# Threshold search, expert gather/scatter indexing and final normalisation reworked in a hand-synchronised post-LN attention and mixture-of-experts layer

A Trainium2 kernel in raw Bass, reviewed for correctness before it was run.

## The reference

~~~python
import numpy as np
import jax
import jax.numpy as jnp
def _softmax(x, axis=-1):
    return jax.nn.softmax(x, axis=axis)
def _gelu(x):
    return jax.nn.gelu(x, approximate=True)
def _silu(x):
    return jax.nn.silu(x)
def _sigmoid(x):
    return jax.nn.sigmoid(x)
def _layernorm(x, axis=-1, eps=1e-05):
    m = jnp.mean(x, axis=axis, keepdims=True)
    v = jnp.var(x, axis=axis, keepdims=True)
    return (x - m) / jnp.sqrt(v + eps)
def _scatter_add(tgt, idx, src, axis=0):
    return tgt.at[idx].add(src)
def _segment_sum(src, seg, n):
    return jax.ops.segment_sum(src, seg, n)
kernel_name = 'mk_seq_postln_d1_jaxref_r8_02c4b4'
def setup_inputs(seed: int=0):
    np.random.seed(seed)
    _w = jnp.asarray
    def _L0_attn_setup():
        import jax, jax.numpy as jnp
        import numpy as np
        DIM = 128
        HEADS = 16
        DIM_HEAD = DIM // HEADS
        LATENT = DIM // 4
        SCALE = DIM_HEAD ** (-0.5)
        key = jax.random.key(seed)
        ks = jax.random.split(key, 8)
        B, S = (2, 256)
        init = lambda k, shape, fan_in: jax.random.normal(k, shape, jnp.float32) * fan_in ** (-0.5)
        return {'x': jax.random.normal(ks[0], (B, S, DIM), jnp.float32), 'Wq': init(ks[1], (DIM, DIM), DIM), 'bq': jnp.zeros((DIM,), jnp.float32), 'Wl': init(ks[2], (DIM, LATENT), DIM), 'bl': jnp.zeros((LATENT,), jnp.float32), 'Wk': init(ks[3], (LATENT, DIM), LATENT), 'bk': jnp.zeros((DIM,), jnp.float32), 'Wv': init(ks[4], (LATENT, DIM), LATENT), 'bv': jnp.zeros((DIM,), jnp.float32), 'Wo': init(ks[5], (DIM, DIM), DIM), 'bo': jnp.zeros((DIM,), jnp.float32)}
    _L0_attn_in = _L0_attn_setup()
    def _L0_ffn_setup():
        import jax, jax.numpy as jnp
        import numpy as np
        B, L, H, E, FF, C = (4, 256, 128, 8, 512, 2)
        key = jax.random.key(seed)
        ks = jax.random.split(key, 6)
        s = 0.02
        return {'x': jax.random.normal(ks[0], (B, L, H), dtype=jnp.float32), 'Wg': jax.random.normal(ks[1], (H, E), dtype=jnp.float32) * s, 'W1': jax.random.normal(ks[2], (E, H, FF), dtype=jnp.float32) * s, 'b1': jnp.zeros((E, FF), dtype=jnp.float32), 'W2': jax.random.normal(ks[3], (E, FF, H), dtype=jnp.float32) * s, 'b2': jnp.zeros((E, H), dtype=jnp.float32)}
    _L0_ffn_in = _L0_ffn_setup()
    _d = {'L0_attn_x': _L0_attn_in['x'], 'L0_attn_Wq': _L0_attn_in['Wq'], 'L0_attn_bq': _L0_attn_in['bq'], 'L0_attn_Wl': _L0_attn_in['Wl'], 'L0_attn_bl': _L0_attn_in['bl'], 'L0_attn_Wk': _L0_attn_in['Wk'], 'L0_attn_bk': _L0_attn_in['bk'], 'L0_attn_Wv': _L0_attn_in['Wv'], 'L0_attn_bv': _L0_attn_in['bv'], 'L0_attn_Wo': _L0_attn_in['Wo'], 'L0_attn_bo': _L0_attn_in['bo'], 'L0_ffn_Wg': _L0_ffn_in['Wg'], 'L0_ffn_W1': _L0_ffn_in['W1'], 'L0_ffn_b1': _L0_ffn_in['b1'], 'L0_ffn_W2': _L0_ffn_in['W2'], 'L0_ffn_b2': _L0_ffn_in['b2']}
    _x0 = _d['L0_attn_x']
    _d['L0_attn_x'] = jax.random.normal(jax.random.fold_in(jax.random.key(seed), 1), (16, 256, 128), dtype=_x0.dtype)
    del _x0
    return _d
def reference(L0_attn_x, L0_attn_Wq, L0_attn_bq, L0_attn_Wl, L0_attn_bl, L0_attn_Wk, L0_attn_bk, L0_attn_Wv, L0_attn_bv, L0_attn_Wo, L0_attn_bo, L0_ffn_Wg, L0_ffn_W1, L0_ffn_b1, L0_ffn_W2, L0_ffn_b2):
    def _L0_attn_ref(x, Wq, bq, Wl, bl, Wk, bk, Wv, bv, Wo, bo):
        import jax, jax.numpy as jnp
        import numpy as np
        DIM = 128
        HEADS = 16
        DIM_HEAD = DIM // HEADS
        LATENT = DIM // 4
        SCALE = DIM_HEAD ** (-0.5)
        B, S, D = x.shape
        H, Dh = (HEADS, DIM_HEAD)
        q = (x @ Wq + bq).reshape(B, S, H, Dh)
        latent = x @ Wl + bl
        k = (latent @ Wk + bk).reshape(B, S, H, Dh)
        v = (latent @ Wv + bv).reshape(B, S, H, Dh)
        scores = jnp.einsum('bihd,bjhd->bhij', q, k) * SCALE
        attn = jax.nn.softmax(scores, axis=-1)
        out = jnp.einsum('bhij,bjhd->bihd', attn, v).reshape(B, S, D)
        out = out @ Wo + bo
        return out
    def _L0_ffn_ref(x, Wg, W1, b1, W2, b2):
        import jax, jax.numpy as jnp
        import numpy as np
        B, L, H, E, FF, C = (4, 256, 128, 8, 512, 2)
        b, l, h = x.shape
        e = Wg.shape[1]
        n = b * l
        k = min(max(int(n * C / e), 1), n)
        xt = x.reshape(n, h)
        S = jax.nn.sigmoid(xt @ Wg).T
        G, I = jax.lax.top_k(S, k)
        ex = xt[I]
        hid = jax.nn.gelu(jnp.einsum('ekh,ehf->ekf', ex, W1) + b1[:, None, :], approximate=False)
        out = (jnp.einsum('ekf,efh->ekh', hid, W2) + b2[:, None, :]) * G[..., None]
        new_x = jnp.zeros_like(xt).at[I.reshape(-1)].add(out.reshape(-1, h))
        return new_x.reshape(b, l, h)
    x = L0_attn_x
    x = _layernorm(x + _L0_attn_ref(x, L0_attn_Wq, L0_attn_bq, L0_attn_Wl, L0_attn_bl, L0_attn_Wk, L0_attn_bk, L0_attn_Wv, L0_attn_bv, L0_attn_Wo, L0_attn_bo), axis=-1)
    x = _layernorm(x + _L0_ffn_ref(x, L0_ffn_Wg, L0_ffn_W1, L0_ffn_b1, L0_ffn_W2, L0_ffn_b2), axis=-1)
    return x
_drawn_inputs = setup_inputs
def setup_inputs(seed=0):
    import zlib
    import numpy as np
    out = dict(_drawn_inputs(seed))
    spreads = {'L0_attn_bq': (0.0, 0.436),
     'L0_attn_bl': (0.0, 0.1),
     'L0_attn_bk': (0.0, 0.8),
     'L0_attn_bv': (0.0, 0.1),
     'L0_attn_bo': (0.0, 0.1),
     'L0_ffn_b1': (0.0, 0.427),
     'L0_ffn_b2': (0.0, 0.1)}
    factors = {}
    for name, (base, spread) in spreads.items():
        noise = np.random.default_rng([zlib.crc32(name.encode()), seed]).standard_normal(out[name].shape)
        drawn = base * np.exp(spread * noise) if base else spread * noise
        out[name] = jnp.asarray(drawn.astype(out[name].dtype))
    for name, factor in factors.items():
        out[name] = (out[name] * factor).astype(out[name].dtype)
    return out
~~~

## The kernel before

This version passed the check below.

Parts that the change does not touch are left out, as marked.

~~~python
from contextlib import ExitStack
import concourse.bass as bass
from concourse import mybir
P = 128
ALU = mybir.AluOpType
ACT = mybir.ActivationFunctionType
AX = mybir.AxisListType.X
F32 = mybir.dt.float32
F32R = mybir.dt.float32r
BF16 = mybir.dt.bfloat16
F16 = mybir.dt.float16
I32 = mybir.dt.int32
U32 = mybir.dt.uint32
BATCHES, SEQ, D = 16, 256, 128
HEADS, DH, LATENT = 16, 8, 32
EXPERTS, FF = 8, 512
TOKENS = BATCHES * SEQ
CAPACITY = TOKENS * 2 // EXPERTS
TILES = TOKENS // P
PAIRS = BATCHES // 2
NPART = TILES * EXPERTS
SCALE = DH ** -0.5
EPS = 1e-5
NR = NG = 4
TERMS = 3
GATED = D + EXPERTS
CHUNKS = CAPACITY // P
SEARCH_STEPS = 12
FBLK = FF // P
ID_BASE = TOKENS // 2
PREP_AT = {0: "xT", 2: "latent", 3: "k", 4: "q", 6: "v"}
MAX_AT = {1: "max3", 5: "max0", 9: "max1", 13: "max2"}
TAIL_AT = {7: "norm0", 8: "norm1", 10: "oT", 11: "y", 14: "xcT", 15: "logits"}
# ... lines 34 to 41 left out
PROLOGUE = [j for j in PREP_AT.values()] + ["max0", "max1", "max2"]
FIRST = [half_jobs(True, True, True, False), half_jobs(False, True, True, True)]
MIDDLE = [half_jobs(True, True, True, True), half_jobs(False, True, True, True)]
LAST = [half_jobs(False, True, True, True), half_jobs(False, True, False, True)]
N_FIRST, N_MIDDLE, N_LAST = (sum(len(h) for h in b) for b in (FIRST, MIDDLE, LAST))
BASE_FIRST = len(PROLOGUE)
BASE_MIDDLE = BASE_FIRST + N_FIRST
BASE_LAST = BASE_MIDDLE + (PAIRS - 2) * N_MIDDLE
BASE_END = BASE_LAST + N_LAST
class Half:
    def __init__(self, n, side, first=False, last=False):
        self.n, self.side, self.b = n, side, 2 * n + side
        self.prep = side == 0 and not last
# ... lines 55 to 68 left out
    def number_in_side_0(self, job):
        return self.pair_base + [j for _, j in self.pair_jobs].index(job)
def passed(engine, waits):
    engine.sem_inc(waits, 1)
def run_pairs(engine, body):
# ... lines 74 to 80 left out
def post_ln_layer(nc, x, Wq, bq, Wl, bl, Wk, bk, Wv, bv, Wo, bo, Wg, W1, b1, W2, b2, out):
    with ExitStack() as ctx:
        def sb(name, shape, dt=F32):
            return ctx.enter_context(nc.sbuf_tensor(name, shape, dt))
        def psum(name, shape):
            return ctx.enter_context(nc.psum_tensor(name, shape, F32))
        def sem(name):
            return ctx.enter_context(nc.semaphore(name))
        q_split = nc.dram_tensor("q_split", [BATCHES, NR, TERMS, DH, NG, SEQ], F32, kind="Internal").ap()
        k_split = nc.dram_tensor("k_split", [BATCHES, NR, TERMS, DH, NG, SEQ], F32, kind="Internal").ap()
        x1_table = nc.dram_tensor("x1_table", [TOKENS, GATED], F32, kind="Internal").ap()
        summed = nc.dram_tensor("summed", [TOKENS, D], F32, kind="Internal").ap()
        token_list = nc.dram_tensor("token_list", [EXPERTS, CAPACITY], U32, kind="Internal").ap()
# ... lines 94 to 147 left out
        den_done, stats_done, mv_done = sem("den_done"), sem("stats_done"), sem("mv_done")
        pool_waits, act_waits, dve_waits = sem("pool_waits"), sem("act_waits"), sem("dve_waits")
        shift_ones, indices_set, own, own_loop = sem("shift_ones"), sem("indices_set"), sem("own"), sem("own_loop")
        var_kept, centred, xc_kept = sem("var_kept"), sem("centred"), sem("xc_kept")
        lg = sb("lg", [P, TILES, EXPERTS])
        lgT = sb("lgT", [P, 2 * P])
        abs_col, abs_row, bound = sb("abs_col", [P, 1]), sb("abs_row", [1, 1]), sb("bound", [1, 1])
        steps3, lo, thr = sb("steps3", [P, 3]), sb("lo", [P, 1]), sb("thr", [P, 3])
        one23 = sb("one23", [P, 3])
        counts = sb("counts", [P, 3])
        above, n_above = sb("above", [P, 3]), sb("n_above", [P, 1])
        lo_hi, bounds = sb("lo_hi", [P, 2, EXPERTS]), sb("bounds", [P, 2, EXPERTS])
        hi_col = sb("hi_col", [P, 1])
        part_i, col_i = sb("part_i", [P, 2], I32), sb("col_i", [P, 2, P], I32)
        part_f = sb("part_f", [P, 2])
# ... lines 163 to 173 left out
        token_i, token_id = sb("token_i", [P, TILES], I32), sb("token_id", [P, TILES])
        hot_a = probs[:].bitcast(F16).rearrange("p a b -> p (a b)").rearrange("p (t e s) -> p t e s", t=TILES, e=EXPERTS)
        hT = sb("hT", [P, 2, FBLK, 512])
        hot_b = hT[:].bitcast(F16).rearrange("p a b c -> p (a b c)").rearrange("p (t e s) -> p t e s", t=TILES, e=EXPERTS)
        picked, index = sb("picked", [P, 2, 32], U32), sb("index", [P, EXPERTS, CHUNKS], U32)
        hits = hT[:, 0, 0:3, 0:P].bitcast(BF16)
        index_now = sb("index_now", [P, 2, CHUNKS], U32)
        w1_buf, w2_buf = sb("w1_buf", [P, 2, FF]), sb("w2_buf", [P, 2, FBLK, D])
        taken = sb("taken", [P, 2, CHUNKS, GATED])
        takenT = kq_full
        y_sum = sb("y_sum", [P, 2, 4, D])
        y_out = v_ones[:].rearrange("p s j h c -> p (s j h c)").rearrange("p (s k d) -> p s k d", s=2, k=CHUNKS)
        f_stats, f_mv = sb("f_stats", [P, TILES, 6]), sb("f_mv", [P, TILES, 2])
        f_sd, f_rstd = sb("f_sd", [P, TILES]), sb("f_rstd", [P, TILES])
        var_rooted, rstd_made, lg_made = sem("var_rooted"), sem("rstd_made"), sem("lg_made")
        pe_a, dve_a = sem("pe_a"), sem("dve_a")
        thr_made, counted, totalled, found = sem("thr_made"), sem("counted"), sem("totalled"), sem("found")
        lo_made, stepped = sem("lo_made"), sem("stepped")
        hot_a_made, hot_b_made, hot_id_made = sem("hot_a_made"), sem("hot_b_made"), sem("hot_id_made")
        rows_scaled, gates_made, table_out = sem("rows_scaled"), sem("gates_made"), sem("table_out")
        sum_out, list_out, index_in = sem("sum_out"), sem("list_out"), sem("index_in")
        w_in = [sem(f"w_in{i}") for i in range(2)]
        index_set = sem("index_set")
        taken_in = [sem(f"taken_in{i}") for i in range(4)]
        turned, turned_copied = sem("turned"), sem("turned_copied")
        up_full, gelu_done = sem("up_full"), sem("gelu_done")
        down_full, y_summed, y_made = sem("down_full"), sem("y_summed"), sem("y_made")
        added = [sem(f"added{i}") for i in range(2)]
        f_in = [sem(f"f_in{i}") for i in range(4)]
        f_statted, f_averaged, f_rooted = sem("f_statted"), sem("f_averaged"), sem("f_rooted")
        f_inverted, f_done, f_out = sem("f_inverted"), sem("f_done"), sem("f_out")
        block = ctx.enter_context(nc.Block())
        x_tiled = x.rearrange("b (s p) d -> p (b s) d", p=P)
        summed_rows = summed.rearrange("(p t) d -> p t d", p=P)
        out_rows = out.rearrange("b s d -> (b s) d").rearrange("(p t) d -> p t d", p=P)
        N_WEIGHTS = 12
        @block.sync
        def _(sp):
            loads = [(wq_nat[:], Wq), (wl[:], Wl), (wk_nat[:], Wk), (wv[:], Wv), (wo[:], Wo), (wg[:], Wg),
                     (bias_rows[:, 0], bq.unsqueeze(0)), (bias_rows[:, 1], bk.unsqueeze(0)),
                     (bias_rows[:, 2], bv.unsqueeze(0)), (bias_rows[:, 3], bo.unsqueeze(0)),
                     (bl_col[:], bl.unsqueeze(1)),
                     (b1_rows[:], b1.rearrange("e (c f) -> (e c) f", f=P))]
# ... lines 217 to 219 left out
            def store_split(pair):
                for cut, parts, dram in ((k_cut, (k_hi, k_lo, k_hi), k_split), (q_cut, (q_hi, q_hi, q_lo), q_split)):
                    sp.wait_ge(cut, pair + 1)
                    for side in range(2):
                        for t, part in enumerate(parts):
                            sp.dma_start(dram[2 * pair + side, :, t].rearrange("r d g i -> r (d g) i"),
                                         part[:, side * SEQ:(side + 1) * SEQ].bitcast(F32)).then_inc(split_stored, 16)
            def load_k(batch, side, buf, done):
                for r in range(NR):
# ... lines 229 to 237 left out
            STORES = 16 * 2 * 2 * TERMS
# ... lines 239 to 276 left out
            sp.wait_ge(rows_scaled, TILES)
            sp.dma_start(summed.rearrange("(t p) d -> p t d", p=P), rows[:, :, 0:D]).then_inc(sum_out, 16)
            sp.wait_ge(gates_made, 1)
            sp.dma_start(x1_table.rearrange("(t p) d -> p t d", p=P), rows[:]).then_inc(table_out, 16)
            sp.wait_ge(found, 1)
            sp.dma_start(token_list.rearrange("(q e) (a b) -> (e a) q b", q=2, b=32), picked[:]).then_inc(list_out, 16)
            sp.wait_ge(list_out, 16)
            sp.dma_start(index[:], token_list.rearrange("e (p c) -> p e c", c=CHUNKS)).then_inc(index_in, 16)
            with sp.Fori(1, EXPERTS // 2) as n:
                for side in range(2):
                    sp.wait_ge(down_full, 4 * (n - 1) + 2 * (side + 1))
                    load_expert(2 * n + side, side)
            for side in range(2):
                sp.wait_ge(added[side], 16 * CHUNKS * EXPERTS // 2)
            QT = TILES // 4
            for q in range(4):
                sp.dma_start(xc_all[:, q * QT:(q + 1) * QT], summed_rows[:, q * QT:(q + 1) * QT]).then_inc(f_in[q], 16)
            for q in range(4):
                sp.wait_ge(f_done, QT * (q + 1))
                sp.dma_start(out_rows[:, q * QT:(q + 1) * QT], xc_all[:, q * QT:(q + 1) * QT]).then_inc(f_out, 16)
            sp.wait_ge(f_out, 64)
        @block.gpsimd
        def _(pool):
            g = nc.gpsimd
            g.memset(ident[:], 0.0).then_inc(hi_done, 1)
            pool.wait_ge(hi_done, 1)
            g.affine_select(out=ident[:], in_=ident[:], compare_op=ALU.not_equal, fill=1.0, base=0,
                            pattern=[[-1, P]], channel_multiplier=1).then_inc(consts_set, 1)
            g.memset(ones[:], 1.0).then_inc(consts_set, 1)
# ... lines 306 to 312 left out
            def split(pair, k_number, q_number):
                for full, hi, lo_, number, done, half_ in (
                        (k_full, k_hi, k_lo, k_number, k_cut, 0), (q_full, q_hi, q_lo, q_number, q_cut, 1)):
                    pool.wait_ge(job_free, number + 1)
                    if type(pair) is not int or pair > 0:
                        pool.wait_ge(split_stored, 16 * 2 * 2 * TERMS * pair)
                        passed(pool, pool_waits)
                    g.tensor_copy(hi[:], full).then_inc(hi_done, 1)
                    pool.wait_ge(hi_done, 3 + 2 * pair + half_ + 1)
                    g.tensor_tensor(lo_[:], full, hi[:].bitcast(F32), ALU.subtract).then_inc(done, 1)
            def copy_v(batch, side):
                passed(pool, pool_waits)
                src = v_stage[:, 2 * side:2 * side + 2].rearrange("p j (h d) -> p j h d", h=HEADS)
                g.tensor_copy(v_ones[:, side, :, :, 0:DH], src).then_inc(v_ready, 1)
            def copy_x(pair):
                g.tensor_copy(x_pair[:], rows[:, bass.ds(4 * pair, 4), 0:D]).then_inc(x_copied, 1)
            def centre(batch):
                pool.wait_ge(mv_done, 2 * batch + 2)
                if not (type(batch) is int and batch == 0):
                    pool.wait_ge(xc_kept, batch)
                passed(pool, pool_waits)
                for i in range(2):
                    g.tensor_scalar(xc[:, i], resid[:, i], mean_var[:, i, 0:1], None, ALU.subtract).then_inc(centred, 1)
                pool.wait_ge(centred, 2 * batch + 2)
                passed(pool, pool_waits)
                g.tensor_copy(xc_all[:, bass.ds(2 * batch, 2)], xc[:]).then_inc(xc_kept, 1)
            g.iota(part_i[:], pattern=[[0, 2]], base=0, channel_multiplier=1).then_inc(indices_set, 1)
            g.iota(col_i[:, 0], pattern=[[0, 16], [1, EXPERTS]], base=0, channel_multiplier=0).then_inc(indices_set, 1)
            g.iota(col_i[:, 1], pattern=[[1, 16], [0, EXPERTS]], base=0, channel_multiplier=0).then_inc(indices_set, 1)
            g.iota(iota32_i[:], pattern=[[1, 32]], base=0, channel_multiplier=0).then_inc(indices_set, 1)
            g.iota(token_i[:], pattern=[[P, TILES]], base=-ID_BASE, channel_multiplier=1).then_inc(indices_set, 1)
            for j in range(3):
                g.memset(one23[:, j:j + 1], j + 1.0).then_inc(indices_set, 1)
            g.memset(ones_b[:], 1.0).then_inc(indices_set, 1)
            pool.wait_ge(indices_set, 9)
            g.affine_select(out=upper_b[:], in_=ones_b[:], compare_op=ALU.is_gt, fill=0.0, base=0,
                            pattern=[[1, P]], channel_multiplier=-1).then_inc(indices_set, 1)
            pool.wait_ge(x_head_in, 32)
            copy_x(0)
            split(0, PROLOGUE.index("k"), PROLOGUE.index("q"))
            pool.wait_ge(job_free, PROLOGUE.index("v") + 1)
            copy_v(0, 0)
            pool.wait_ge(x_rest_in, 16)
# ... lines 356 to 372 left out
            for q in range(4):
                ts = slice(q * TILES // 4, (q + 1) * TILES // 4)
                pool.wait_ge(hot_b_made, q + 1)
                ids = token_id[:, ts].unsqueeze(2).unsqueeze(3).to_broadcast([P, TILES // 4, EXPERTS, 32])
                g.tensor_tensor(hot_b[:, ts], hot_b[:, ts], ids, ALU.mult).then_inc(hot_id_made, 1)
            pool.wait_ge(index_in, 16)
            pool.wait_ge(table_out, 16)
            pool.wait_ge(sum_out, 16)
            def gather(n, side, again):
                e = 2 * n + side
                g.tensor_copy(index_now[:, side], index[:, bass.ds(e, 1)].rearrange("p o c -> p (o c)")).then_inc(index_set, 1)
                pool.wait_ge(index_set, e + 1)
                if again:
                    pool.wait_ge(y_made, 8 * (e - 2) + 8)
                passed(pool, pool_waits)
                for c in range(CHUNKS):
                    g.indirect_dma_start(taken[:, side, c], None, x1_table,
                                         bass.IndirectOffsetOnAxis(ap=index_now[:, side, c:c + 1], axis=0)
                                         ).then_inc(taken_in[2 * side + c // 4], 16)
            def scatter(n, side, first=False):
                e = 2 * n + side
                if not first:
                    before = 16 * CHUNKS * (n if side == 0 else n + 1)
                    pool.wait_ge(added[1 - side], before)
                for c in range(CHUNKS):
                    pool.wait_ge(y_made, 8 * e + c + 1)
                    passed(pool, pool_waits)
                    g.indirect_dma_start(summed, bass.IndirectOffsetOnAxis(ap=index_now[:, side, c:c + 1], axis=0),
                                         y_out[:, side, c], None, compute_op=ALU.add).then_inc(added[side], 16)
            gather(0, 0, False)
            gather(0, 1, False)
            with pool.Fori(1, EXPERTS // 2) as n:
                for side in range(2):
                    scatter(n - 1, side)
                    pool.wait_ge(added[side], 16 * CHUNKS * n)
                    gather(n, side, True)
            for side in range(2):
                scatter(EXPERTS // 2 - 1, side)
        @block.scalar
        def _(act):
            s = nc.scalar
# ... lines 414 to 416 left out
            def evacuate(job, number):
                if job not in ("xT", "latent", "k", "q", "v", "oT", "xcT"):
                    return
                act.wait_ge(job_full, number + 1)
# ... lines 421 to 439 left out
            def half(h):
                for k in range(HEADS):
# ... lines 442 to 455 left out
                    if k == 11:
# ... lines 457 to 459 left out
                        s.copy(oT_raw[:, 0:2].rearrange("p r i -> p (r i)"),
                               ps_pv[:].rearrange("p r i -> p (r i)")).then_inc(o_copied, 1)
            run_pairs(act, half)
            evacuate("oT", BASE_END + 2)
# ... lines 464 to 468 left out
            with act.Fori(0, TILES) as t:
                s.activation(rows[:, bass.ds(t, 1), 0:D].rearrange("p o d -> p (o d)"),
                             xc_all[:, bass.ds(t, 1)].rearrange("p o d -> p (o d)"),
                             ACT.Copy, scale=rstd[:, bass.ds(t, 1)]).then_inc(rows_scaled, 1)
            act.wait_ge(lg_made, 1)
            s.activation(rows[:, :, D:GATED], lg[:], ACT.Sigmoid).then_inc(gates_made, 1)
            def gelu(n, blk):
                for f in range(FBLK):
                    act.wait_ge(up_full, 16 * n + 4 * blk + f + 1)
                    if f == 0 and not (type(n) is int and blk < 2):
                        act.wait_ge(down_full, 4 * n + blk - 1)
                    passed(act, act_waits)
                    s.activation(hT[:, blk % 2, f], ps_first[:, f], ACT.Gelu,
                                 bias=b1_cols[:, bass.ds(FBLK * (2 * n + blk // 2) + f, 1)]).then_inc(gelu_done, 1)
            for blk in range(4):
                gelu(0, blk)
            with act.Fori(1, EXPERTS // 2) as n:
                for blk in range(4):
                    gelu(n, blk)
            QT = TILES // 4
            for q in range(4):
                act.wait_ge(f_averaged, QT * (q + 1))
                s.activation(f_sd[:, q * QT:(q + 1) * QT].unsqueeze(2), f_mv[:, q * QT:(q + 1) * QT, 1:2], ACT.Sqrt,
                             bias=eps_col[:, 0:1]).then_inc(f_rooted, 1)
        @block.tensor
        def _(pe):
# ... lines 495 to 499 left out
            for i in range(2):
                t_.matmul(ps_pv[:, 0, i:i + 1], bias_perm[:, i], ones[0:1, 0:1], start=True, stop=True)
            t_.transpose(ps_pv[:, 0, 32:32 + EXPERTS * FBLK], b1_rows[:], ident[0:EXPERTS * FBLK, 0:EXPERTS * FBLK])
            for i in range(2):
                mm = t_.matmul(ps_second[:, i], ones[0:1, :], b2_row[:, i * 512:(i + 1) * 512], start=True, stop=True)
            mm.then_inc(bias_made, 1)
            def run_job(job, number, batch, tail_batch=None):
                if not (type(number) is int and number == 0):
                    pe.wait_ge(job_free, number)
# ... lines 509 to 619 left out
            for i, job in enumerate(TAIL_AT.values()):
                run_job(job, BASE_END + i, None, BATCHES - 1)
            dv = [0]
            def dve_step(n=1):
# ... lines 624 to 626 left out
            for i in range(2):
                mm = t_.transpose(ps_job[:, i * P:(i + 1) * P], lg[:, 16 * i:16 * i + 16].rearrange("p t e -> p (t e)"), ident[:])
            mm.then_inc(pe_a, 1)
            dve_step()
            t_.transpose(ps_pv[0:1, 0, 0:P], abs_col[:], ident[:]).then_inc(pe_a, 1)
            dve_step()
            t_.matmul(ps_job[:, 0:1], ones[0:1, :], bound[:], start=True, stop=True).then_inc(pe_a, 1)
            with pe.Fori(0, SEARCH_STEPS) as n:
                pe.wait_ge(counted, 3 * n + 3)
                t_.matmul(ps_pv[:, 0, 0:3], same_e[:], counts[:], start=True, stop=True).then_inc(totalled, 1)
            dve_step()
            t_.matmul(ps_job[:, 0:2 * EXPERTS], ones[:], lo_hi[:].rearrange("p a e -> p (a e)"), start=True,
                      stop=True).then_inc(pe_a, 1)
            dve_step()
            t_.matmul(ps_pv[:, 0, 0:EXPERTS], ones_b[:], gt_sum[:], start=True, stop=True).then_inc(pe_a, 1)
            def prefix(mask, which):
                flat = mask[:].rearrange("p t e -> p (t e)")
                for i in range(2):
                    mm = t_.matmul(ps_pv[:, 1, i:i + 1], flat[:, i * P:(i + 1) * P], ones_b[:, 0:1], start=True, stop=True)
                mm.then_inc(pe_a, 1)
                dve_step()
                t_.matmul(ps_job[:, 0:NPART], upper_b[:], flat, start=True, stop=False, skip_group_check=True)
                first = tile_sum[:, which, 0:1].to_broadcast([P, P])
                second = tile_sum[:, which, 1:2].to_broadcast([P, P])
                t_.matmul(ps_job[:, 0:P], first, before_b[:], start=False, stop=False, skip_group_check=True)
                t_.matmul(ps_job[:, P:2 * P], first, same_eb[:], start=False, stop=False, skip_group_check=True)
# ... lines 653 to 711 left out
        def _(dve):
# ... lines 713 to 734 left out
            def evacuate(job, number, batch, tail):
# ... lines 736 to 743 left out
                elif job.startswith("norm"):
                    i = int(job[4])
                    heads = ps_job[:].rearrange("p (h c) -> p h c", c=32)
                    v.reciprocal(den[:].unsqueeze(2), heads[:, :, DH:DH + 1]).then_inc(den_done, 1)
                    dve.wait_ge(den_done, 2 * tail + i + 1)
                    ins = v.tensor_tensor(o_nat[:, i].rearrange("p (h d) -> p h d", d=DH), heads[:, :, 0:DH],
# ... lines 750 to 759 left out
                if job == "y":
                    dve.wait_ge(job_free, number + 1)
                    for i in range(2):
                        v.bn_stats(stats[:, i], resid[:, i]).then_inc(stats_done, 1)
                    dve.wait_ge(stats_done, 2 * tail + 2)
                    passed(dve, dve_waits)
                    for i in range(2):
                        v.bn_aggr(mean_var[:, i], stats[:, i]).then_inc(mv_done, 1)
                    dve.wait_ge(mv_done, 2 * tail + 2)
                    v.tensor_copy(var_all[:, bass.ds(2 * tail, 2)].unsqueeze(2), mean_var[:, :, 1:2]).then_inc(var_kept, 1)
            for k in range(HEADS):
                if k % 2:
# ... lines 772 to 776 left out
            def half(h):
                for k in range(HEADS):
                    if h.nxt and k % 2:
                        take_maxima(h.b + 1, k)
                    if k == 3 and h.prev:
                        dve.wait_ge(pv_done, 4 * h.b)
                        v.tensor_copy(oT_raw[:, 2:4], ps_pv[:]).then_inc(o_copied, 1)
                    if k in h.jobs:
                        job, number = h.jobs[k]
                        evacuate(job, number, h.b if job == "max3" else h.b + 1, h.b - 1)
            run_pairs(dve, half)
            dve.wait_ge(pv_done, 4 * BATCHES)
            v.tensor_copy(oT_raw[:, 2:4], ps_pv[:]).then_inc(o_copied, 1)
            for i, job in enumerate(TAIL_AT.values()):
                evacuate(job, BASE_END + i, None, BATCHES - 1)
            made, chained = [0], [0]
            def for_pe(ins):
                made[0] += 1
                ins.then_inc(dve_a, 1)
                dve.wait_ge(dve_a, made[0])
            def link(ins):
                chained[0] += 1
                ins.then_inc(own, 1)
                dve.wait_ge(own, chained[0])
            read = [0]
            def from_pe():
                read[0] += 1
                dve.wait_ge(pe_a, read[0])
            dve.wait_ge(indices_set, 10)
            v.tensor_copy(iota32[:], iota32_i[:])
            v.tensor_copy(token_id[:], token_i[:])
            link(v.tensor_scalar(part_i[:, 0:1], part_i[:, 0:1], EXPERTS - 1, None, ALU.bitwise_and))
            link(v.tensor_scalar(part_i[:, 1:2], part_i[:, 1:2], 3, None, ALU.arith_shift_right))
            link(v.tensor_copy(part_f[:], part_i[:]))
            link(v.tensor_scalar(same_e[:], col_i[:, 0], part_f[:, 0:1], None, ALU.is_equal))
            link(v.tensor_copy(same_eb[:], same_e[:]))
            link(v.scalar_tensor_tensor(out=before_b[:], in0=col_i[:, 1], scalar=part_f[:, 1:2], in1=same_e[:],
                                        op0=ALU.is_gt, op1=ALU.mult))
            dve.wait_ge(var_rooted, 1)
            v.reciprocal(rstd[:], rstd[:]).then_inc(rstd_made, 1)
            dve.wait_ge(rstd_made, 1)
            v.tensor_tensor(lg[:], logits[:], rstd[:].unsqueeze(2).to_broadcast([P, TILES, EXPERTS]),
                            ALU.mult).then_inc(lg_made, 1)
            dve.wait_ge(lg_made, 1)
            for_pe(v.memset(abs_row[:], 0.0))
            from_pe()
            link(v.tensor_copy(lgT[:], ps_job[:, 0:2 * P]))
            for_pe(v.tensor_reduce(abs_col[:], lgT[:], AX, ALU.max, apply_absolute_value=True))
            from_pe()
            link(v.tensor_reduce(abs_row[:], ps_pv[0:1, 0, 0:P], AX, ALU.max))
            link(v.tensor_scalar(bound[:].bitcast(I32), abs_row[:].bitcast(I32), 0x7F800000, None, ALU.bitwise_and))
            for_pe(v.tensor_scalar(bound[:], bound[:], 2.0, 1e-30, ALU.mult, ALU.max))
            from_pe()
            link(v.tensor_scalar(lo[:], ps_job[:, 0:1], -1.0, None, ALU.mult))
            link(v.tensor_scalar(steps3[:], one23[:], lo[:, 0:1], -0.5, ALU.mult, ALU.mult))
            with dve.Fori(0, SEARCH_STEPS) as n:
                v.tensor_scalar(thr[:], steps3[:], lo[:, 0:1], None, ALU.add).then_inc(thr_made, 1)
                dve.wait_ge(thr_made, n + 1)
                for j in range(3):
                    v.tensor_scalar(hits[:, j], lgT[:], thr[:, j:j + 1], None, ALU.is_ge, ALU.add,
                                    accum_out=counts[:, j:j + 1]).then_inc(counted, 1)
                dve.wait_ge(totalled, n + 1)
                v.tensor_scalar(above[:], ps_pv[:, 0, 0:3], CAPACITY - 0.5, None, ALU.is_ge, ALU.add,
                                accum_out=n_above[:]).then_inc(own_loop, 1)
                dve.wait_ge(own_loop, n + 1)
                v.scalar_tensor_tensor(out=lo[:], in0=n_above[:], scalar=steps3[:, 0:1], in1=lo[:],
                                       op0=ALU.mult, op1=ALU.add).then_inc(lo_made, 1)
                dve.wait_ge(lo_made, n + 1)
                v.tensor_scalar(steps3[:], steps3[:], 0.25, None, ALU.mult).then_inc(stepped, 1)
                dve.wait_ge(stepped, n + 1)
            link(v.scalar_tensor_tensor(out=hi_col[:], in0=steps3[:, 0:1], scalar=4.0, in1=lo[:],
                                        op0=ALU.mult, op1=ALU.add))
            link(v.tensor_scalar(lo_hi[:, 0], ident[:, 0:EXPERTS], lo[:, 0:1], None, ALU.mult))
            for_pe(v.tensor_scalar(lo_hi[:, 1], ident[:, 0:EXPERTS], hi_col[:, 0:1], None, ALU.mult))
            from_pe()
            link(v.tensor_copy(bounds[:].rearrange("p a e -> p (a e)"), ps_job[:, 0:2 * EXPERTS]))
            wide = [P, TILES, EXPERTS]
            link(v.tensor_tensor(gt[:], lg[:], bounds[:, 1].unsqueeze(1).to_broadcast(wide), ALU.is_ge))
            with nc.allow_low_precision("counts up to 32 are exact in bfloat16"):
                for_pe(v.tensor_reduce(gt_sum[:], gt[:].rearrange("p t e -> p e t"), AX, ALU.add))
            link(v.tensor_tensor(ge[:], lg[:], bounds[:, 0].unsqueeze(1).to_broadcast(wide), ALU.is_ge))
            from_pe()
            link(v.tensor_copy(gt_all[:], ps_pv[:, 0, 0:EXPERTS]))
            for_pe(v.tensor_tensor(tie[:], ge[:], gt[:], ALU.subtract))
            from_pe()
            for_pe(v.tensor_copy(tile_sum[:, 0], ps_pv[:, 1, 0:2]))
            from_pe()
            ranks = ps_job[:, 0:NPART].rearrange("p (t e) -> p t e", e=EXPERTS)
            link(v.tensor_tensor(rank[:], ranks, gt_all[:].unsqueeze(1).to_broadcast(wide), ALU.add))
            link(v.scalar_tensor_tensor(out=ge[:], in0=rank[:], scalar=CAPACITY - 0.5, in1=tie[:],
                                        op0=ALU.is_lt, op1=ALU.mult))
# ... lines 868 to 872 left out
            from_pe()
            link(v.tensor_tensor(slot[:], ps_job[:, 0:NPART], off_slot[:], ALU.add))
            link(v.tensor_scalar(slot_a[:], slot[:], 5, None, ALU.arith_shift_right))
            link(v.tensor_scalar(slot_b[:], slot[:], 31, None, ALU.bitwise_and))
            for q in range(4):
                ts = slice(q * TILES // 4, (q + 1) * TILES // 4)
                cols = slice(q * NPART // 4, (q + 1) * NPART // 4)
                shape = [P, NPART // 4, 32]
                for hot, part, done in ((hot_a, slot_a, hot_a_made), (hot_b, slot_b, hot_b_made)):
                    v.tensor_tensor(hot[:, ts].rearrange("p t e s -> p (t e) s"), iota32[:].unsqueeze(1).to_broadcast(shape),
                                    part[:, cols].unsqueeze(2).to_broadcast(shape), ALU.is_equal).then_inc(done, 1)
            from_pe()
            for e in range(4):
                ins = v.tensor_scalar(picked[32 * e:32 * e + 32], ps_second[32 * e:32 * e + 32, :, 32 * e:32 * e + 32],
                                      float(ID_BASE), None, ALU.add)
            ins.then_inc(found, 1)
            def copy_turned(n, blk):
                dve.wait_ge(turned, 4 * n + blk + 1)
                v.tensor_copy(takenT[:, blk % 2], ps_job[:]).then_inc(turned_copied, 1)
            def gate(n, blk):
                side, hb = divmod(blk, 2)
                e = 2 * n + side
                dve.wait_ge(down_full, 4 * n + blk + 1)
                b2_rows = b2_all[:, bass.ds(e, 1)].to_broadcast([P, 4, D])
                v.tensor_tensor(y_sum[:, blk % 2], ps_second[:, blk % 2].rearrange("p (c d) -> p c d", c=4), b2_rows,
                                ALU.add).then_inc(y_summed, 1)
                dve.wait_ge(y_summed, 4 * n + blk + 1)
                if hb == 0 and not (type(n) is int and n == 0):
                    dve.wait_ge(added[side], 16 * CHUNKS * n)
                for c in range(4):
                    ch = 4 * hb + c
                    v.tensor_scalar(y_out[:, side, ch], y_sum[:, blk % 2, c], taken[:, side, ch, bass.ds(D + e, 1)],
                                    None, ALU.mult).then_inc(y_made, 1)
            for blk in range(4):
                copy_turned(0, blk)
                if blk:
                    gate(0, blk - 1)
            with dve.Fori(1, EXPERTS // 2) as n:
                for blk in range(4):
                    copy_turned(n, blk)
                    if blk:
                        gate(n, blk - 1)
                    else:
                        gate(n - 1, 3)
            gate(EXPERTS // 2 - 1, 3)
            QT = TILES // 4
            for q in range(4):
                dve.wait_ge(f_in[q], 16)
                with dve.Fori(QT * q, QT * (q + 1)) as t:
                    row = xc_all[:, bass.ds(t, 1)].rearrange("p o d -> p (o d)")
                    v.bn_stats(f_stats[:, bass.ds(t, 1)].rearrange("p o s -> p (o s)"), row).then_inc(f_statted, 1)
                dve.wait_ge(f_statted, QT * (q + 1))
                for t in range(QT * q, QT * (q + 1)):
                    v.bn_aggr(f_mv[:, t], f_stats[:, t]).then_inc(f_averaged, 1)
            for q in range(4):
                dve.wait_ge(f_rooted, q + 1)
                v.reciprocal(f_rstd[:, QT * q:QT * (q + 1)], f_sd[:, QT * q:QT * (q + 1)]).then_inc(f_inverted, 1)
                dve.wait_ge(f_inverted, q + 1)
                with dve.Fori(QT * q, QT * (q + 1)) as t:
                    row = xc_all[:, bass.ds(t, 1)].rearrange("p o d -> p (o d)")
                    v.tensor_scalar(row, row, f_mv[:, bass.ds(t, 1), 0:1].rearrange("p o s -> p (o s)"),
                                    f_rstd[:, bass.ds(t, 1)], ALU.subtract, ALU.mult).then_inc(f_done, 1)
_INS = ['L0_attn_x', 'L0_attn_Wq', 'L0_attn_bq', 'L0_attn_Wl', 'L0_attn_bl', 'L0_attn_Wk', 'L0_attn_bk',
        'L0_attn_Wv', 'L0_attn_bv', 'L0_attn_Wo', 'L0_attn_bo', 'L0_ffn_Wg', 'L0_ffn_W1', 'L0_ffn_b1',
        'L0_ffn_W2', 'L0_ffn_b2']
def kernel(**inputs):
    import numpy as _np
    import concourse.bacc as _bacc
    from concourse import mybir as _mybir
    from concourse.bass_utils import run_bass_kernel_spmd as _run
    nc = _bacc.Bacc("TRN2", target_bir_lowering=False, num_devices=1)
    arrays, args = {}, []
    for name in _INS:
        a = _np.ascontiguousarray(inputs[name])
        arrays[f"in_{name}"] = a
        args.append(nc.dram_tensor(f"in_{name}", a.shape, _mybir.dt.from_np(a.dtype), kind="ExternalInput").ap())
    out = nc.dram_tensor("out", (BATCHES, SEQ, D), F32, kind="ExternalOutput").ap()
# ... lines 950 to 952 left out
~~~

## The change

The change shortens three serial stretches after attention. The per-expert threshold search is unrolled and works from a precomputed table of step widths, so each step needs two chained Vector operations after the counts return, and one addition moves under the matmul. The gather and the scatter get separate index buffers, so the next expert's gather no longer waits for the previous scatter to land. The final layer norm is unrolled, and each quarter is normalised right after the statistics of the next one.

~~~diff
--- before.py
+++ after.py
@@ -151,10 +151,11 @@
         var_kept, centred, xc_kept = sem("var_kept"), sem("centred"), sem("xc_kept")
         lg = sb("lg", [P, TILES, EXPERTS])
         lgT = sb("lgT", [P, 2 * P])
         abs_col, abs_row, bound = sb("abs_col", [P, 1]), sb("abs_row", [1, 1]), sb("bound", [1, 1])
-        steps3, lo, thr = sb("steps3", [P, 3]), sb("lo", [P, 1]), sb("thr", [P, 3])
-        one23 = sb("one23", [P, 3])
+        bound_col = sb("bound_col", [P, 1])
+        quarters, widths = sb("quarters", [P, SEARCH_STEPS + 1, 4]), sb("widths", [P, SEARCH_STEPS + 1, 4])
+        thr, next_thr = sb("thr", [P, 4]), sb("next_thr", [P, 4])
         counts = sb("counts", [P, 3])
         above, n_above = sb("above", [P, 3]), sb("n_above", [P, 1])
         lo_hi, bounds = sb("lo_hi", [P, 2, EXPERTS]), sb("bounds", [P, 2, EXPERTS])
         hi_col = sb("hi_col", [P, 1])
@@ -176,9 +177,9 @@
         hT = sb("hT", [P, 2, FBLK, 512])
         hot_b = hT[:].bitcast(F16).rearrange("p a b c -> p (a b c)").rearrange("p (t e s) -> p t e s", t=TILES, e=EXPERTS)
         picked, index = sb("picked", [P, 2, 32], U32), sb("index", [P, EXPERTS, CHUNKS], U32)
         hits = hT[:, 0, 0:3, 0:P].bitcast(BF16)
-        index_now = sb("index_now", [P, 2, CHUNKS], U32)
+        from_index, to_index = sb("from_index", [P, 2, CHUNKS], U32), sb("to_index", [P, 2, CHUNKS], U32)
         w1_buf, w2_buf = sb("w1_buf", [P, 2, FF]), sb("w2_buf", [P, 2, FBLK, D])
         taken = sb("taken", [P, 2, CHUNKS, GATED])
         takenT = kq_full
         y_sum = sb("y_sum", [P, 2, 4, D])
@@ -187,14 +188,13 @@
         f_sd, f_rstd = sb("f_sd", [P, TILES]), sb("f_rstd", [P, TILES])
         var_rooted, rstd_made, lg_made = sem("var_rooted"), sem("rstd_made"), sem("lg_made")
         pe_a, dve_a = sem("pe_a"), sem("dve_a")
         thr_made, counted, totalled, found = sem("thr_made"), sem("counted"), sem("totalled"), sem("found")
-        lo_made, stepped = sem("lo_made"), sem("stepped")
         hot_a_made, hot_b_made, hot_id_made = sem("hot_a_made"), sem("hot_b_made"), sem("hot_id_made")
         rows_scaled, gates_made, table_out = sem("rows_scaled"), sem("gates_made"), sem("table_out")
         sum_out, list_out, index_in = sem("sum_out"), sem("list_out"), sem("index_in")
         w_in = [sem(f"w_in{i}") for i in range(2)]
-        index_set = sem("index_set")
+        from_set, to_set = sem("from_set"), sem("to_set")
         taken_in = [sem(f"taken_in{i}") for i in range(4)]
         turned, turned_copied = sem("turned"), sem("turned_copied")
         up_full, gelu_done = sem("up_full"), sem("gelu_done")
         down_full, y_summed, y_made = sem("down_full"), sem("y_summed"), sem("y_made")
@@ -206,8 +206,9 @@
         x_tiled = x.rearrange("b (s p) d -> p (b s) d", p=P)
         summed_rows = summed.rearrange("(p t) d -> p t d", p=P)
         out_rows = out.rearrange("b s d -> (b s) d").rearrange("(p t) d -> p t d", p=P)
         N_WEIGHTS = 12
+        QT = TILES // 4
         @block.sync
         def _(sp):
             loads = [(wq_nat[:], Wq), (wl[:], Wl), (wk_nat[:], Wk), (wv[:], Wv), (wo[:], Wo), (wg[:], Wg),
                      (bias_rows[:, 0], bq.unsqueeze(0)), (bias_rows[:, 1], bk.unsqueeze(0)),
@@ -287,9 +288,8 @@
                     sp.wait_ge(down_full, 4 * (n - 1) + 2 * (side + 1))
                     load_expert(2 * n + side, side)
             for side in range(2):
                 sp.wait_ge(added[side], 16 * CHUNKS * EXPERTS // 2)
-            QT = TILES // 4
             for q in range(4):
                 sp.dma_start(xc_all[:, q * QT:(q + 1) * QT], summed_rows[:, q * QT:(q + 1) * QT]).then_inc(f_in[q], 16)
             for q in range(4):
                 sp.wait_ge(f_done, QT * (q + 1))
@@ -340,12 +340,10 @@
             g.iota(col_i[:, 0], pattern=[[0, 16], [1, EXPERTS]], base=0, channel_multiplier=0).then_inc(indices_set, 1)
             g.iota(col_i[:, 1], pattern=[[1, 16], [0, EXPERTS]], base=0, channel_multiplier=0).then_inc(indices_set, 1)
             g.iota(iota32_i[:], pattern=[[1, 32]], base=0, channel_multiplier=0).then_inc(indices_set, 1)
             g.iota(token_i[:], pattern=[[P, TILES]], base=-ID_BASE, channel_multiplier=1).then_inc(indices_set, 1)
-            for j in range(3):
-                g.memset(one23[:, j:j + 1], j + 1.0).then_inc(indices_set, 1)
             g.memset(ones_b[:], 1.0).then_inc(indices_set, 1)
-            pool.wait_ge(indices_set, 9)
+            pool.wait_ge(indices_set, 6)
             g.affine_select(out=upper_b[:], in_=ones_b[:], compare_op=ALU.is_gt, fill=0.0, base=0,
                             pattern=[[1, P]], channel_multiplier=-1).then_inc(indices_set, 1)
             pool.wait_ge(x_head_in, 32)
             copy_x(0)
@@ -379,33 +377,41 @@
             pool.wait_ge(table_out, 16)
             pool.wait_ge(sum_out, 16)
             def gather(n, side, again):
                 e = 2 * n + side
-                g.tensor_copy(index_now[:, side], index[:, bass.ds(e, 1)].rearrange("p o c -> p (o c)")).then_inc(index_set, 1)
-                pool.wait_ge(index_set, e + 1)
                 if again:
                     pool.wait_ge(y_made, 8 * (e - 2) + 8)
+                    passed(pool, pool_waits)
+                g.tensor_copy(from_index[:, side], index[:, bass.ds(e, 1)].rearrange("p o c -> p (o c)")).then_inc(from_set, 1)
+                pool.wait_ge(from_set, e + 1)
                 passed(pool, pool_waits)
                 for c in range(CHUNKS):
                     g.indirect_dma_start(taken[:, side, c], None, x1_table,
-                                         bass.IndirectOffsetOnAxis(ap=index_now[:, side, c:c + 1], axis=0)
+                                         bass.IndirectOffsetOnAxis(ap=from_index[:, side, c:c + 1], axis=0)
                                          ).then_inc(taken_in[2 * side + c // 4], 16)
             def scatter(n, side, first=False):
                 e = 2 * n + side
+                if not (type(n) is int and n == 0):
+                    pool.wait_ge(added[side], 16 * CHUNKS * n)
+                    passed(pool, pool_waits)
+                g.tensor_copy(to_index[:, side], index[:, bass.ds(e, 1)].rearrange("p o c -> p (o c)")).then_inc(to_set, 1)
+                pool.wait_ge(to_set, e + 1)
                 if not first:
                     before = 16 * CHUNKS * (n if side == 0 else n + 1)
                     pool.wait_ge(added[1 - side], before)
                 for c in range(CHUNKS):
                     pool.wait_ge(y_made, 8 * e + c + 1)
                     passed(pool, pool_waits)
-                    g.indirect_dma_start(summed, bass.IndirectOffsetOnAxis(ap=index_now[:, side, c:c + 1], axis=0),
+                    g.indirect_dma_start(summed, bass.IndirectOffsetOnAxis(ap=to_index[:, side, c:c + 1], axis=0),
                                          y_out[:, side, c], None, compute_op=ALU.add).then_inc(added[side], 16)
             gather(0, 0, False)
             gather(0, 1, False)
-            with pool.Fori(1, EXPERTS // 2) as n:
+            for side in range(2):
+                scatter(0, side, first=(side == 0))
+                gather(1, side, True)
+            with pool.Fori(2, EXPERTS // 2) as n:
                 for side in range(2):
                     scatter(n - 1, side)
-                    pool.wait_ge(added[side], 16 * CHUNKS * n)
                     gather(n, side, True)
             for side in range(2):
                 scatter(EXPERTS // 2 - 1, side)
         @block.scalar
@@ -484,9 +490,8 @@
                 gelu(0, blk)
             with act.Fori(1, EXPERTS // 2) as n:
                 for blk in range(4):
                     gelu(n, blk)
-            QT = TILES // 4
             for q in range(4):
                 act.wait_ge(f_averaged, QT * (q + 1))
                 s.activation(f_sd[:, q * QT:(q + 1) * QT].unsqueeze(2), f_mv[:, q * QT:(q + 1) * QT, 1:2], ACT.Sqrt,
                              bias=eps_col[:, 0:1]).then_inc(f_rooted, 1)
@@ -630,9 +635,9 @@
             dve_step()
             t_.transpose(ps_pv[0:1, 0, 0:P], abs_col[:], ident[:]).then_inc(pe_a, 1)
             dve_step()
             t_.matmul(ps_job[:, 0:1], ones[0:1, :], bound[:], start=True, stop=True).then_inc(pe_a, 1)
-            with pe.Fori(0, SEARCH_STEPS) as n:
+            for n in range(SEARCH_STEPS):
                 pe.wait_ge(counted, 3 * n + 3)
                 t_.matmul(ps_pv[:, 0, 0:3], same_e[:], counts[:], start=True, stop=True).then_inc(totalled, 1)
             dve_step()
             t_.matmul(ps_job[:, 0:2 * EXPERTS], ones[:], lo_hi[:].rearrange("p a e -> p (a e)"), start=True,
@@ -801,9 +806,12 @@
             read = [0]
             def from_pe():
                 read[0] += 1
                 dve.wait_ge(pe_a, read[0])
-            dve.wait_ge(indices_set, 10)
+            for n in range(SEARCH_STEPS + 1):
+                for j in range(4):
+                    v.memset(quarters[:, n, j:j + 1], 0.5 * j * 0.25 ** n)
+            dve.wait_ge(indices_set, 7)
             v.tensor_copy(iota32[:], iota32_i[:])
             v.tensor_copy(token_id[:], token_i[:])
             link(v.tensor_scalar(part_i[:, 0:1], part_i[:, 0:1], EXPERTS - 1, None, ALU.bitwise_and))
             link(v.tensor_scalar(part_i[:, 1:2], part_i[:, 1:2], 3, None, ALU.arith_shift_right))
@@ -826,28 +834,24 @@
             link(v.tensor_reduce(abs_row[:], ps_pv[0:1, 0, 0:P], AX, ALU.max))
             link(v.tensor_scalar(bound[:].bitcast(I32), abs_row[:].bitcast(I32), 0x7F800000, None, ALU.bitwise_and))
             for_pe(v.tensor_scalar(bound[:], bound[:], 2.0, 1e-30, ALU.mult, ALU.max))
             from_pe()
-            link(v.tensor_scalar(lo[:], ps_job[:, 0:1], -1.0, None, ALU.mult))
-            link(v.tensor_scalar(steps3[:], one23[:], lo[:, 0:1], -0.5, ALU.mult, ALU.mult))
-            with dve.Fori(0, SEARCH_STEPS) as n:
-                v.tensor_scalar(thr[:], steps3[:], lo[:, 0:1], None, ALU.add).then_inc(thr_made, 1)
-                dve.wait_ge(thr_made, n + 1)
+            link(v.tensor_copy(bound_col[:], ps_job[:, 0:1]))
+            link(v.tensor_scalar(widths[:], quarters[:], bound_col[:, 0:1], None, ALU.mult))
+            link(v.tensor_scalar(thr[:], widths[:, 0], bound_col[:, 0:1], None, ALU.subtract))
+            for n in range(SEARCH_STEPS):
                 for j in range(3):
-                    v.tensor_scalar(hits[:, j], lgT[:], thr[:, j:j + 1], None, ALU.is_ge, ALU.add,
+                    v.tensor_scalar(hits[:, j], lgT[:], thr[:, j + 1:j + 2], None, ALU.is_ge, ALU.add,
                                     accum_out=counts[:, j:j + 1]).then_inc(counted, 1)
+                v.tensor_scalar(next_thr[:], widths[:, n + 1], thr[:, 0:1], None, ALU.add).then_inc(thr_made, 1)
                 dve.wait_ge(totalled, n + 1)
-                v.tensor_scalar(above[:], ps_pv[:, 0, 0:3], CAPACITY - 0.5, None, ALU.is_ge, ALU.add,
-                                accum_out=n_above[:]).then_inc(own_loop, 1)
-                dve.wait_ge(own_loop, n + 1)
-                v.scalar_tensor_tensor(out=lo[:], in0=n_above[:], scalar=steps3[:, 0:1], in1=lo[:],
-                                       op0=ALU.mult, op1=ALU.add).then_inc(lo_made, 1)
-                dve.wait_ge(lo_made, n + 1)
-                v.tensor_scalar(steps3[:], steps3[:], 0.25, None, ALU.mult).then_inc(stepped, 1)
-                dve.wait_ge(stepped, n + 1)
-            link(v.scalar_tensor_tensor(out=hi_col[:], in0=steps3[:, 0:1], scalar=4.0, in1=lo[:],
+                link(v.tensor_scalar(above[:], ps_pv[:, 0, 0:3], CAPACITY - 0.5, None, ALU.is_ge, ALU.add,
+                                     accum_out=n_above[:]))
+                link(v.scalar_tensor_tensor(out=thr[:], in0=widths[:, n, 1:2].to_broadcast([P, 4]), scalar=n_above[:, 0:1],
+                                            in1=next_thr[:], op0=ALU.mult, op1=ALU.add))
+            link(v.scalar_tensor_tensor(out=hi_col[:], in0=widths[:, SEARCH_STEPS, 1:2], scalar=4.0, in1=thr[:, 0:1],
                                         op0=ALU.mult, op1=ALU.add))
-            link(v.tensor_scalar(lo_hi[:, 0], ident[:, 0:EXPERTS], lo[:, 0:1], None, ALU.mult))
+            link(v.tensor_scalar(lo_hi[:, 0], ident[:, 0:EXPERTS], thr[:, 0:1], None, ALU.mult))
             for_pe(v.tensor_scalar(lo_hi[:, 1], ident[:, 0:EXPERTS], hi_col[:, 0:1], None, ALU.mult))
             from_pe()
             link(v.tensor_copy(bounds[:].rearrange("p a e -> p (a e)"), ps_job[:, 0:2 * EXPERTS]))
             wide = [P, TILES, EXPERTS]
@@ -885,8 +889,16 @@
             for e in range(4):
                 ins = v.tensor_scalar(picked[32 * e:32 * e + 32], ps_second[32 * e:32 * e + 32, :, 32 * e:32 * e + 32],
                                       float(ID_BASE), None, ALU.add)
             ins.then_inc(found, 1)
+            def normalise(q):
+                part = slice(QT * q, QT * (q + 1))
+                dve.wait_ge(f_rooted, q + 1)
+                v.reciprocal(f_rstd[:, part], f_sd[:, part]).then_inc(f_inverted, 1)
+                dve.wait_ge(f_inverted, q + 1)
+                for t in range(QT * q, QT * (q + 1)):
+                    v.tensor_scalar(xc_all[:, t], xc_all[:, t], f_mv[:, t, 0:1], f_rstd[:, t:t + 1], ALU.subtract,
+                                    ALU.mult).then_inc(f_done, 1)
             def copy_turned(n, blk):
                 dve.wait_ge(turned, 4 * n + blk + 1)
                 v.tensor_copy(takenT[:, blk % 2], ps_job[:]).then_inc(turned_copied, 1)
             def gate(n, blk):
@@ -914,25 +926,18 @@
                         gate(n, blk - 1)
                     else:
                         gate(n - 1, 3)
             gate(EXPERTS // 2 - 1, 3)
-            QT = TILES // 4
             for q in range(4):
                 dve.wait_ge(f_in[q], 16)
-                with dve.Fori(QT * q, QT * (q + 1)) as t:
-                    row = xc_all[:, bass.ds(t, 1)].rearrange("p o d -> p (o d)")
-                    v.bn_stats(f_stats[:, bass.ds(t, 1)].rearrange("p o s -> p (o s)"), row).then_inc(f_statted, 1)
+                for t in range(QT * q, QT * (q + 1)):
+                    v.bn_stats(f_stats[:, t], xc_all[:, t]).then_inc(f_statted, 1)
                 dve.wait_ge(f_statted, QT * (q + 1))
                 for t in range(QT * q, QT * (q + 1)):
                     v.bn_aggr(f_mv[:, t], f_stats[:, t]).then_inc(f_averaged, 1)
-            for q in range(4):
-                dve.wait_ge(f_rooted, q + 1)
-                v.reciprocal(f_rstd[:, QT * q:QT * (q + 1)], f_sd[:, QT * q:QT * (q + 1)]).then_inc(f_inverted, 1)
-                dve.wait_ge(f_inverted, q + 1)
-                with dve.Fori(QT * q, QT * (q + 1)) as t:
-                    row = xc_all[:, bass.ds(t, 1)].rearrange("p o d -> p (o d)")
-                    v.tensor_scalar(row, row, f_mv[:, bass.ds(t, 1), 0:1].rearrange("p o s -> p (o s)"),
-                                    f_rstd[:, bass.ds(t, 1)], ALU.subtract, ALU.mult).then_inc(f_done, 1)
+                if q:
+                    normalise(q - 1)
+            normalise(3)
 _INS = ['L0_attn_x', 'L0_attn_Wq', 'L0_attn_bq', 'L0_attn_Wl', 'L0_attn_bl', 'L0_attn_Wk', 'L0_attn_bk',
         'L0_attn_Wv', 'L0_attn_bv', 'L0_attn_Wo', 'L0_attn_bo', 'L0_ffn_Wg', 'L0_ffn_W1', 'L0_ffn_b1',
         'L0_ffn_W2', 'L0_ffn_b2']
 def kernel(**inputs):
~~~

## The check

The check is the build for the chip, then a run in the instruction-level simulator with its race detector on. The run must end, and the outputs must be finite and agree with the reference within bounds. The ways it can end:

A. it passes
B. a data race: two accesses to the same memory (SBUF, PSUM or DRAM) that nothing orders, a PSUM bank conflict among them
C. a semaphore race: a wait that different increments can meet, or an increment or clear that is not ordered with a wait and can change what the wait sees
D. deadlock or hang: instructions wait on each other for ever, whether the build finds the cycle, the simulator stops, or the run times out
E. NaN or inf turns up in an output or on the way
F. wrong values: finite, but they differ from the reference by more than the check allows
G. a read of memory that was never written or still holds another tile's data, or an access out of bounds
H. the build refuses the kernel: no space, an operand or instruction that the hardware rules do not allow, or a check of the builder such as low-precision accumulation
I. the chip stops the program with an error

## The review, before the run

**Index buffers (Pool), the riskiest part.**
- `from_index[:, side]` is rewritten after `pool.wait_ge(y_made, 8 * (e - 2) + 8)`. Expert e-2's last gate implies `down_full`, `turned` and both `taken_in` halves of that expert. Its gather has therefore landed and no longer reads the indices. The same wait protects `taken[:, side]` from the gate's reads.
- `to_index[:, side]` is rewritten after `pool.wait_ge(added[side], 16 * CHUNKS * n)`. For `scatter(1, side)` that is 128, exactly the 8 DMAs of `scatter(0, side)` at 16 each. `scatter(3, side)` waits for 384.
- For n = 0 the wait is skipped and the buffer is fresh.
- `from_set` and `to_set` rise once per expert in order 0..7, and each copy is waited on at e+1.

**Semaphore ambiguity and order of scatters.**
- `added[side]` can pass 128n only after Pool itself has waited for 128n, so no wait can be met by a partial mix of two scatters.
- Cross-side order holds. Side 1 waits `added[0] >= 128(n+1)` and side 0 waits `added[1] >= 128n`. `first=True` drops only a wait for 0.
- The overlap gained is gather against scatter. The gather reads `x1_table` and the scatter updates `summed`.

**Deadlock.**
- The Pool order is gathers 0 and 1, scatter 0, gather 2, scatter 1, gather 3, then `Fori(2, 4)`.
- `gate(1, 0)` waits for `added[0] >= 128`, from a scatter already issued.
- `copy_turned(n, 0)` needs gather (n, 0), which needs the gates of (n-1, 0) and scatters already issued. No cycle appears.

**`indices_set`.** There are five iotas and one memset (6), then the affine_select (7). The new waits, 6 on Pool and 7 on Vector, match. PE reads `ones_b` and `upper_b` only after `dve_a`, behind Vector's wait. An unshown consumer still waiting for 10 would hang, but none is needed.

**Search synchronisation.**
- The 52 `quarters` memsets carry no semaphore. Later `link` waits on the same in-order engine cover them, as they already cover the bare `iota32` and `token_id` copies.
- `next_thr` is also not waited on directly. The `link` on `above` follows it and completes before the operation that reads it.
- `thr` is overwritten after `totalled` and `link`, when the three counting operations and `next_thr` have read it.
- `counts` is rewritten after `totalled`, so PE has read it. `ps_pv` is rewritten only after three more `counted`, issued after the linked read.
- PE waits 3n+3 and Vector waits n+1, over 12 steps on both sides. `pe_a` and `dve_a` counts are unchanged.

**Search values.**
- Initially `thr` is B·{0, .5, 1, 1.5} − B, that is {−B, −B/2, 0, B/2}, and `thr[:, j + 1]` gives the old three thresholds.
- Each update is lo + n_above·w_n + widths[n+1], the old recurrence reassociated.
- B is a power of two. The last thresholds used are multiples of 2^-23·B, so they are exact in fp32.
- Column 0 adds a zero width. The final upper bound adds 4·2^-25·B = 2^-23·B, as before.
- `widths[:, n + 1]` reaches index 12 of 13. The broadcast of `widths[:, n, 1:2]` to [P, 4] is legal, and every Vector operand starts at partition 0.

**Final normalisation.**
- `normalise(q-1)` needs `f_rooted >= q`, which needs `f_averaged >= 8q`, already issued by Vector. There is no circular wait with ScalarE.
- `f_rooted` also orders the `f_mv` reads after `bn_aggr`. The `f_statted` wait orders in-place writes after the `bn_stats` reads.
- `f_done` reaches 8 per quarter, in order, matching the stores on SP.
- Quarters of `f_mv`, `f_sd` and `xc_all` are disjoint byte ranges.

**Scope and space.** `QT` is now defined once outside, with no local assignment left to shadow it. SBUF grows by roughly half a KiB per partition. One semaphore fewer is declared.

**Least trust.** The gather running ahead of the scatter, with `from_index` guarded only through the chain from `taken_in` to `y_made`. That chain closes for both halves.

Chances: A 0.88, B 0.04, C 0.02, D 0.02, E 0.005, F 0.015, G 0.005, H 0.01, I 0.005.

Forecast: A

## The result

The version passed the check.

## Why

The check passed. Nothing above leaves a part of the change out, so the account below comes from the code.

**Two index buffers.**
- The old gather waited `pool.wait_ge(added[side], 16 * CHUNKS * n)` before it touched `index_now`. That wait is gone from the gather, which is sound only because scatters now read `to_index`.
- With one shared buffer, the `tensor_copy` in `gather(1, 0)` would directly follow the issue of `scatter(0, 0)`. It would rewrite indices whose DMAs nothing had waited for.
- `from_index[:, side]` is rewritten after `y_made >= 8 * (e - 2) + 8`. The scatter of expert e-2 comes just before in Pool order, and its last chunk waits for the same number.
- `to_index[:, side]` is rewritten after `added[side] >= 16 * CHUNKS * n`. Cross-side waits already cover this: `scatter(0, 1)` waits for `added[0] >= 128` before `scatter(1, 0)` starts.
- Those cross-side waits also keep two accumulating scatters into `summed` apart. `first=(side == 0)` drops only a wait for 0.

**Counts.**
- Each scatter adds 8 × 16 = 128 to its `added`. The next on that side is issued after 128n has been waited for, so each multiple of 128 that is waited for has one meaning. SP's 512 is four scatters.
- `indices_set` gets 5 iotas, 1 memset and 1 affine_select. The waits became 6 and 7. A wait left at 9 or 10 would never be met.
- `from_set` and `to_set` rise once per expert in order.

**The unrolled search.**
- `link` counts in Python, through `chained[0]`. Inside `dve.Fori` it would be counted once, and later trips would pass a wait already met. The plain `range(SEARCH_STEPS)` makes `link` legal there.
- `next_thr` has no wait of its own. It is issued before the linked `above`, and its reader is issued after that link.
- PE's next matmul into `ps_pv` needs three more `counted`, which follow the linked read of `ps_pv`. `counts` is rewritten only after `totalled`.

**Values.**
- The first `thr` is {-B, -B/2, 0, B/2}, and `thr[:, j + 1:j + 2]` skips the lower bound. Using `j` would have shifted all three tests.
- Column 0 of `quarters` is zero, so `next_thr[:, 0]` is the old lower bound, and adding `n_above` widths gives the new one.
- B is a power of two unless the 1e-30 floor acts. The last tested step is 2^-23·B, so the thresholds used are exact. The table has 13 rows because step 11 reads row 12, and `hi_col` adds four of its widths, again 2^-23·B.

**Final normalisation.**
- `normalise(q - 1)` follows the `bn_aggr` calls of quarter q. ScalarE needs only `f_averaged` from quarter q-1, already issued.
- Calling `normalise(q)` ahead of its own `bn_aggr` calls would have made Vector wait for ScalarE and ScalarE wait for Vector.

**Not settled.** PE's waits on `taken_in` are in lines left out. That the gate follows the landing of the gather there is supported by the earlier version, which passed with the same gate reading `taken`. No timing is shown, so the gain in speed is not run.

## On a chip

A run on a chip is not shown. The Trainium skill's page "VectorE: DVE Perf Modes" measured stale same-engine reads with no semaphore between neighbouring Vector operations; `next_thr` has both an operation and a waited semaphore before its reader, so that hazard looks closed. How the gather and scatter DMAs, which the change lets overlap further, behave on a chip and how long they take there is shown by nothing above.

## The review in hindsight

The forecast was right. The deciding step was the index-buffer trace: the gather lost its `added` wait, and the review found the separate buffer and the remaining waits that make this safe, with 128 and 384 counted out. The search recurrence was also worked through in numbers rather than accepted as equivalent.

One link was stated more firmly than the printed code allows. "Expert e-2's last gate implies `down_full`, `turned` and both `taken_in` halves of that expert" runs through PE code that is left out. The firmer argument is that the passing version had the same gate reading `taken`, which would race if nothing ordered it after the gather.

The review also did not notice that its two key waits are redundant. The preceding scatter's last chunk already waits for the gather's `y_made` value, and the cross-side `added` waits already cover the rewrite of `to_index`. That does not by itself settle the place it trusted least, since a second wait for the same `y_made` value does not show that the gather has landed.

## What to carry to other kernels

When a wait is removed so that two transfers can overlap, list every buffer that wait protected, index buffers included, and find for each a separate buffer or another wait. When a loop is unrolled or rolled, check helpers that count semaphores at build time: they count emitted instructions, and a runtime loop emits its body once but runs it many times, so check that each counted instruction runs exactly once. When increments are dropped from a shared semaphore, recount every wait on it, on every engine.
